# A change to a kernel

A Trainium2 kernel in Tile. Each change is traced through the code before it is run; then its result is given, and at the end why.

## The inputs

From the reference program:

~~~python
kernel_name = 'mk_gnn_resnorm_d1_gnn_r16_4ca5b6'
~~~

The reference program's inputs, by name, type and shape:

~~~text
x: float32 [3125, 768]
src: int32 [53125]
dst: int32 [53125]
edge_type_3: int32 [53125]
L0_gnn_W1: float32 [3, 768, 768]
L0_gnn_q1: float32 [768, 4]
L0_gnn_k1: float32 [768, 4]
L0_gnn_b1: float32 [768]
L0_gnn_W2: float32 [3, 768, 768]
L0_gnn_q2: float32 [768, 1]
L0_gnn_k2: float32 [768, 1]
L0_gnn_b2: float32 [768]
~~~

## The kernel

This version passes the check below. Parts that the changes do not touch are left out, as marked.

~~~python
from contextlib import ExitStack
import concourse.bass as bass
import concourse.tile as tile
from concourse import mybir
from concourse._compat import with_exitstack
from concourse.masks import make_identity
F32 = mybir.dt.float32
F32R = mybir.dt.float32r
F16 = mybir.dt.float16
BF = mybir.dt.bfloat16
I32 = mybir.dt.int32
AF = mybir.ActivationFunctionType
# ... lines 13 to 17 left out
P = 128
# ... lines 19 to 26 left out
SL = 17
# ... lines 28 to 42 left out
):
# ... lines 44 to 47 left out
    NB = (N + P - 1) // P
# ... lines 49 to 52 left out
    H1 = l1["H"]
# ... lines 54 to 62 left out
    V, S, G, T = nc.vector, nc.scalar, nc.gpsimd, nc.tensor
    OOB = float(1 << 20)
    dram = ctx.enter_context(tc.tile_pool(name="fdram", bufs=1, space=DRAM))
    keep = ctx.enter_context(tc.tile_pool(name="keep", bufs=1))
# ... lines 67 to 77 left out
    row = keep.tile([P, P], F32, name="frow")
    G.iota(row, pattern=[[1, P]], base=0, channel_multiplier=0, allow_small_or_imprecise_dtypes=True)
# ... lines 80 to 97 left out
    dl = keep.tile([P, NB, SL + 1], F32, name="fdl")
    rel = keep.tile([P, NB, SL], F32, name="rel")
    pall = keep.tile([P, NB, SL, H1], F32, name="pall")
# ... lines 101 to 110 left out
    class Buffers:
# ... lines 112 to 116 left out
        def __getitem__(self, key):
            t = share[self.at[key]]
            return t if key[0] == "row" else t[:, :D]
# ... lines 120 to 137 left out
    def prepare(work, bank, wide, half):
# ... lines 139 to 157 left out
        V.tensor_scalar(dB, di, BIG, None, op0=ALU.mult)
# ... lines 159 to 165 left out
        V.scalar_tensor_tensor(rx, si, float(R), ti, op0=ALU.mult, op1=ALU.add)
# ... lines 167 to 189 left out
        V.tensor_tensor(junk, dB, win[:, P:ET + P], op=ALU.is_equal)
# ... lines 191 to 211 left out
    def split_parts(work, pts, w, name="t"):
        parts = []
        for i, pt in enumerate(pts):
            H, L = (work.tile([P, 2, w if name != "t" else 2 * P], F32R, name=f"{name}{s}{i}",
                              bufs=2 if name == "t" else 1) for s in "HL")
            S.copy(H[:, :, :w], pt[:, :, :w])
# ... lines 218 to 228 left out
    def weights_kq(buf, work, psum, bank, wk, kqs, wH, wL, nodes, more):
# ... lines 230 to 239 left out
        def turn(m):
            raw = [buf["W", 2 * m + c] for c in range(2)]
            pts = transposes(psum, raw)
            for c in range(2):
                i = 2 * m + c
                S.copy(wH[:, i, :D], raw[c])
# ... lines 246 to 248 left out
        def product(m, parts):
# ... lines 250 to 253 left out
            S.copy(sm[:16], pk[:16, :2 * P])
# ... lines 255 to 277 left out
    def nodes_kq(buf, pre, work, psum, bank, wk, kqs, wH, wL, qq, more, edges_ready):
# ... lines 279 to 289 left out
        def product(m, parts):
# ... lines 291 to 294 left out
            S.copy(sm[:48, :w], pk[:48])
            return sm
        def place(m, sm):
# ... lines 298 to 304 left out
            S.copy(g[:, :nb], pb[:, :48 * nb].rearrange("p (c k) -> p c k", c=nb))
# ... lines 306 to 314 left out
        def first(i):
            g, i = divmod(i, 3)
            r, c = divmod(g, 2)
            if i == 0 and c == 0:
                buf.want("row", r)
# ... lines 320 to 328 left out
            o = buf["row", r]
            if c == 0:
                G.memset(o.rearrange("p (h f) -> p h f", h=H1)[:, :, F1:CW], 1.0)
            S.copy(o.rearrange("p (h f) -> p h f", h=H1)[:, 2 * c:2 * c + 2, :F1],
                   po.pop(g)[:, :HALF].rearrange("p (h f) -> p h f", h=2))
            if c == 1:
                nc.scalar.dma_start(tab1[:P * R, :].rearrange("(p r) f -> p r f", r=R)[:, r, :], o)
                buf.free("row", r)
# ... lines 337 to 367 left out
    def slot(k):
        return divmod(k - SLF + SL, SL) if k >= SLF else (0, k)
# ... lines 370 to 387 left out
    def at(t, rw, off, ap, s):
        c = t[rw:rw + 1, bass.ds(s + (FRONT + off), 1)]
# ... lines 390 to 419 left out
    def phase1(pre, work, psum, wH, wL, qq):
# ... lines 421 to 439 left out
        def a_index2(b):
            pT = st[b]["pi"]
            c = SL + 1
            V.tensor_scalar(dl[:, b, :], pT[:, c:2 * c], 1.0 / BIG, n_all[:, b:b + 1], op0=ALU.mult,
                            op1=ALU.subtract)
            inv = work.tile([P, SL], F32, name="inv", bufs=2)
            V.tensor_scalar(inv, dl[:, b, :SL], float(P), OOB, op0=ALU.is_ge, op1=ALU.mult)
# ... lines 447 to 453 left out
        def a_next(b):
            s = st[b]
            pT = s["pi"]
            T.matmul(pT[:, 64:65], ident[0:1, 0:1].to_broadcast([1, P]), dl[0:1, b, slots(b):slots(b) + 1],
# ... lines 458 to 464 left out
            V.tensor_scalar(junk, dl[:, b, :SL], own, 0.0, op0=ALU.is_lt, op1=ALU.add, accum_out=s["cnt"])
# ... lines 466 to 487 left out
        def a_q(b):
            s = st[b]
            V.tensor_scalar(s["sT"], s["sT"], cols[:, b:b + 1], None, op0=ALU.is_equal)
            s["oh"] = work.tile([P, SL, R * 3], F32, name="oh", bufs=2)
            V.tensor_tensor(s["oh"], rel[:, b, :, None].to_broadcast([P, SL, R * 3]),
                            rel3.rearrange("p r s -> p (r s)")[:, None, :].to_broadcast([P, SL, R * 3]),
                            op=ALU.is_equal)
# ... lines 495 to 503 left out
        def a_q3(b):
# ... lines 505 to 509 left out
            for c in range(2):
                n = min(hs, SL - c * hs)
                V.tensor_tensor(tq[:, c * hs:c * hs + n],
                                pq[:, c, :n * nq].rearrange("p (j h k) -> p j h k", j=n, h=H1),
                                s["oh"][:, c * hs:c * hs + n, None, :].to_broadcast([P, n, H1, R * 3]), op=ALU.mult)
            s["qe"] = work.tile([P, SL, H1], F32, name="qe", bufs=2)
            V.tensor_reduce(s["qe"], tq, AX.X, ALU.add)
        def a_alpha(b):
# ... lines 518 to 521 left out
            V.scalar_tensor_tensor(s["al"][:, 1:SL + 1, :], a, NEG_SLOPE, a, op0=ALU.mult, op1=ALU.max)
# ... lines 523 to 529 left out
        def a_scan(b):
# ... lines 531 to 538 left out
            S.activation(s["e"], s["e"], AF.Exp)
# ... lines 540 to 542 left out
        def a_put(b):
            V.tensor_copy(pall[:, b].rearrange("p j h -> p (j h)"), st.pop(b)["pa"][:, 3 * P:3 * P + H1 * SL])
# ... lines 545 to 556 left out
        def d_split(b):
            xr, p3 = st.pop(("x", b))
            xT = xt[b].rearrange("p s (c t) n -> p s c (t n)", c=2)
            S.copy(xT[:, 0], p3)
# ... lines 561 to 580 left out
        def d_row(b, r, c):
# ... lines 582 to 586 left out
            S.copy(to, po[:, :HALF].rearrange("p (h f) -> p h f", h=2))
# ... lines 588 to 601 left out
        def w_split(i):
            w = w2.pop(i)
            hl = work.tile([P, 2, D], F32R, name="w2hl", bufs=1)
            S.copy(hl[:, 0, :], w)
            V.tensor_sub(hl[:, 1, :], w, hl[:, 0, :].bitcast(F32))
            for s in range(2):
                j = work.tile([P, D], BF, name="w2j", bufs=1)
                V.scalar_tensor_tensor(j, w, 1.0, kq2[:, s, :], op0=ALU.mult, op1=ALU.mult,
                                       accum_out=wkq2[:, i, s:s + 1])
            nc.sync.dma_start(w2_d[i * P:(i + 1) * P, :].rearrange("p (s f) -> p s f", s=2), hl.bitcast(F32))
        a_index(0)
        a_index2(0)
        for j in range(SLF):
            a_gather(0, j)
        a_next(0)
        a_next2(0)
        a_load(pre, 1)
        q1s = work.tile([P, NB, H1 * R, 3], BF, name="q1s", bufs=1)
        split3([q1s[:, :, :, i] for i in range(3)], qq.rearrange("p b h r -> p b (h r)"), work, [P, NB, H1 * R])
        nc.sync.dma_start(q1_d[:NP, :].rearrange("(b p) k -> p b k", p=P), q1s.rearrange("p b k s -> p b (k s)"))
        nc.sync.dma_start(q1_d[NP:, :], als[0].rearrange("p j h -> p (j h)")[:, :H1 * R * 3 // 2].bitcast(BF))
        d_turn(1)
        d_split(1)
        x_load(pre, 2)
        for b in range(2):
            a_load2(work, b)
        def a_gathers(b):
            for j in range(slots(b)):
                a_gather(b, j)
        def a_loads(b):
            a_load(pre, b)
        def a_loads2(b):
            a_load2(work, b)
        def x_next(b):
            x_load(pre, b)
        GB = NB - 4
        groups = [(b, r, c) for b in range(1, GB) for r in range(R) for c in range(2)]
        groups += [(b, r, c) for r in range(R) for b in range(GB, NB) for c in range(2)]
        ev = {}
        chain = ((-6, a_index), (-6, a_index2), (-5, a_gathers), (-5, a_next), (-4, a_next2))
        for b in range(1, NB):
            for d, f in chain:
                ev.setdefault(6 * b + d + (b == 1), []).append((f, b))
        steps = ((-10, a_loads), (-9, a_loads2), (1, a_q), (2, a_q2),
                 (2, a_window), (3, a_q3), (4, a_alpha), (5, a_max), (6, a_scan), (7, a_back), (8, a_put))
        for b in reversed(range(NB)):
            for d, f in steps:
                d += 2 * (d >= 4 and b < 8) + (b == 2 and d == -10)
                if 6 * b + d >= 0:
                    ev.setdefault(6 * b + d, []).append((f, b))
        ev[6 * NB - 10].append((lambda b: a_last(), 0))
        for b in range(2, GB + 1):
            for d, f, o in ((-8, d_turn, 0), (-7, d_split, 0), (-7, x_next, 1)):
                ev.setdefault(6 * b + d, []).append((f, b + o))
        for n in range(max(ev) + 1):
            for f, b in ev.get(n, ()):
                f(b)
            b, i = divmod(n, 6)
            if n == 2:
                nc.sync.dma_start(share[3][:, :D], x[:P, :])
            if n == 8:
                V.tensor_add(share[4][:, :D], share[3][:, :D], b2r)
                nc.sync.dma_start(xb_d[:P, :], share[4][:, :D])
            m = n - 6 * (GB - 1)
            if m in (1, 3, 5):
                d_turn(GB + 1 + m // 2)
                d_split(GB + 1 + m // 2)
                if m < 5:
                    x_load(pre, GB + 2 + m // 2)
            if m in (9, 17):
                w2s = second_weights(m // 16, wH, wL)
            if 9 <= m < 25:
                next(w2s, None)
            if 2 <= b < 2 + R * DT:
                if i == 0:
                    w_load(b - 2)
                if i == 2:
                    w_split(b - 2)
            if n < len(groups):
                d_group(n, *groups[n])
# ... lines 682 to 687 stand in the diff
        gs = share
        NG = len(gs)
        rows = [work.tile([P, RW], F32, name=f"r2_{i}", bufs=1) for i in range(3)]
        for t in rows:
            V.memset(t[:, D + 2:D + 3], 1.0)
            V.memset(t[:, D + 3:], 0.0)
        st = {}
        blk = {}
        order = range(NB)
        ends2 = ends
        def gather(k):
# ... lines 699 to 713 stand in the diff
            for h in range(H1):
                c = slice(h * CW, (h + 1) * CW)
                S.activation(H[:, c], g[:, c], AF.Copy, scale=pall[:, b, j, h:h + 1])
            sel = work.tile([P, P], F32R, name="sel", bufs=4)
            (V if k % 3 == 0 else G).tensor_scalar(sel, row, dl[:, b, j:j + 1], None, op0=ALU.is_equal)
            st[k] = [sel, H]
        def low(k):
            if whole(k):
                return
            b, j = slot(k)
            g = gs[k % NG]
            H = st[k][1]
            L = work.tile([P, RW], F32R, name="L", bufs=3)
            for h in range(H1):
                c = slice(h * CW, (h + 1) * CW)
                V.scalar_tensor_tensor(L[:, c], g[:, c], pall[:, b, j, h:h + 1], H[:, c].bitcast(F32),
                                       op0=ALU.mult, op1=ALU.subtract)
            st[k].append(L)
        def sums(k):
            b, j = slot(k)
            if j == 0:
                blk[b] = {"acc": psum.tile([P, 2, 512], F32, name="acc", bufs=2)}
            acc = blk[b]["acc"]
            if whole(k):
                sel = st.pop(k)
                for h in range(H1):
                    c = slice(h % 2 * CW, (h % 2 + 1) * CW)
                    T.matmul(acc[:, h // 2, c], sel[:, h], gs[k % NG][:, h * CW:(h + 1) * CW], start=False,
                             stop=(k in ends2), skip_group_check=True)
                return
            sel, H, L = st.pop(k)
            for i, a in enumerate((H, L)):
                for c in range(2):
                    T.matmul(acc[:, c, :HW], sel, a[:, c * HW:(c + 1) * HW], start=(j == 0 and i == 0),
                             stop=(k in ends2 and i == 1), skip_group_check=True)
        def e_y(b):
            s = blk[b]
            acc = s["acc"][:, :, :HW].rearrange("p c (h f) -> p c h f", h=2)
            rz = work.tile([P, 2, 2], F32, name="rz", bufs=2)
            V.tensor_scalar(rz, acc[:, :, :, F1], EPS, None, op0=ALU.add)
            V.reciprocal(rz, rz)
            y = s["y"] = work.tile([P, D], F32, name="y", bufs=1)
            for h in range(H1):
                f = slice(h * F1, (h + 1) * F1)
                V.scalar_tensor_tensor(y[:, f], acc[:, h // 2, h % 2, :F1], rz[:, h // 2, h % 2:h % 2 + 1],
                                       bias1[:, f], op0=ALU.mult, op1=ALU.add)
        def e_x(b):
            s = blk[b]
            s["ey"] = work.tile([P, D], F32, name="ey", bufs=1)
            S.activation(s["ey"], s["y"], AF.Exp)
        def e_h(b):
            s = blk[b]
            V.tensor_scalar(s["ey"], s["ey"], 1.0, -1.0, op0=ALU.min, op1=ALU.add)
            V.scalar_tensor_tensor(s["ey"], s["y"], 0.0, s["ey"], op0=ALU.max, op1=ALU.add)
        def e_t(b):
            s = blk[b]
            pt = psum.tile([P, 2, 512], F32, name="pt", bufs=1)
            s["hT"] = work.tile([P, 2, DT, P], F32R, name="hT", bufs=2)
            for t in range(DT):
                T.transpose(pt[:, t // 3, (t % 3) * P:(t % 3 + 1) * P], s["ey"][:, t * P:(t + 1) * P], ident)
            s["pt"] = pt
        def e_s(b):
            s = blk[b]
            p3 = s["pt"][:, :, :3 * P]
            hT = s["hT"].rearrange("p s (c t) n -> p s c (t n)", c=2)
            S.copy(hT[:, 0], p3)
        def e_s2(b):
            s = blk[b]
            p3 = s["pt"][:, :, :3 * P]
            hT = s["hT"].rearrange("p s (c t) n -> p s c (t n)", c=2)
            V.tensor_sub(hT[:, 1], p3, hT[:, 0].bitcast(F32))
        def d_part(b, r, c, i):
            s = blk[b]
            if i == 0:
                s["po", r, c] = psum.tile([P, 512], F32, name="po", bufs=2)
            po, hT = s["po", r, c], s["hT"]
            wd = HW if c == 0 else HALF
            sl = slice(c * HW, c * HW + wd)
            for t in (2 * i, 2 * i + 1):
                for n, (k, w) in enumerate(((0, wH), (0, wL), (1, wH))):
                    T.matmul(po[:, :wd], hT[:, k, t, :], w[:, r * DT + t, sl], start=(t == 0 and n == 0),
                             stop=(t == DT - 1 and n == 2))
        def d_row(b, r, c):
# ... lines 797 to 800 left out
            S.copy(o[:, c * HW:c * HW + wd], po[:, :wd])
# ... lines 802 to 850 left out
    def phase3(work, psum):
# ... lines 852 to 865 left out
        def gather(k):
            b, j = slot(k)
# ... lines 868 to 883 left out
        def a_spread2(b, i):
            s = blk[b]
            bc, n = s["bc", i]
            S.copy(s["sT"][:, 4 * i * P:4 * i * P + n], bc[:, :n])
        def a_q(b):
            s = blk[b]
            V.tensor_scalar(s["sT"], s["sT"], cols[:, b:b + 1], None, op0=ALU.is_equal)
            s["oh"] = work.tile([P, SL, R * 3], F32, name="oh", bufs=2)
            V.tensor_tensor(s["oh"], rel[:, b, :, None].to_broadcast([P, SL, R * 3]),
                            rel3.rearrange("p r s -> p (r s)")[:, None, :].to_broadcast([P, SL, R * 3]),
                            op=ALU.is_equal)
# ... lines 895 to 907 left out
        def a_alpha(b):
# ... lines 909 to 919 left out
            V.scalar_tensor_tensor(al[:, 1:SL + 1], a, NEG_SLOPE, a, op0=ALU.mult, op1=ALU.max)
# ... lines 921 to 934 left out
        def a_exp(b):
            e = blk[b]["e"]
            S.activation(e, e, AF.Exp)
# ... lines 938 to 940 left out
        def a_put(b):
# ... lines 942 to 945 left out
            V.tensor_scalar(s["np"], s["pa"][:, 3 * P:3 * P + SL], -1.0, None, op0=ALU.mult)
        def whole(k):
            return k % 3 == 0 if late(k) else k * WHOLE[0] % WHOLE[1] < WHOLE[0]
        def late(k):
            return k >= NK - SL
        def high(k):
            b, j = slot(k)
            g = gs[:, k % NG, :]
            p = blk[b]["p"][:, j:j + 1]
            if whole(k):
                sel = work.tile([P, P], F32, name="selp", bufs=4)
                S.activation(sel, row, AF.Abs, bias=dl[:, b, j:j + 1], scale=-1.0)
                S.activation(sel, sel, AF.Relu, bias=p, scale=blk[b]["np"][:, j:j + 1])
                st[k] = [sel, g]
                return
            H = work.tile([P, RW], F32R, name="H", bufs=4)
            S.activation(H, g, AF.Copy, scale=p)
            sel = work.tile([P, P], F32R, name="sel", bufs=4)
            (G if late(k) else V).tensor_scalar(sel, row, dl[:, b, j:j + 1], None, op0=ALU.is_equal)
            st[k] = [sel, H]
        def low(k):
            if whole(k):
                return
            b, j = slot(k)
            g = gs[:, k % NG, :]
            L = work.tile([P, RW], F32R, name="L", bufs=3)
            V.scalar_tensor_tensor(L, g, blk[b]["p"][:, j:j + 1], st[k][1].bitcast(F32), op0=ALU.mult, op1=ALU.subtract)
            st[k].append(L)
        def sums(k):
            b, j = slot(k)
            sel, *parts = st.pop(k)
# ... lines 977 to 979 left out
            for i, a in enumerate(parts):
                for c in range(2):
                    T.matmul(acc[:, c, :HW], sel, a[:, c * HW:(c + 1) * HW], start=(j == 0 and i == 0),
                             stop=(k in ends and i == len(parts) - 1))
        def e_y(b):
# ... lines 985 to 991 left out
            V.scalar_tensor_tensor(yc, acc[:, :, :HALF], rz, yc, op0=ALU.mult, op1=ALU.add)
# ... lines 993 to 1002 left out
        def e_sd(b):
            sd = blk[b]["sd"]
            S.activation(sd, sd, AF.Sqrt)
        def e_low(b):
# ... lines 1007 to 1010 left out
            V.scalar_tensor_tensor(s["low"], s["mv"][:, 0:1], -1.0, sd, op0=ALU.mult, op1=ALU.mult)
        def e_out(b):
            s = blk[b]
            y = s["y"]
            S.activation(y, y, AF.Identity, bias=s["low"], scale=s["sd"])
# ... lines 1016 to 1055 left out
    with tc.manual_schedule():
        with tc.tile_pool(name="share", bufs=1) as pool:
            share = [pool.tile([P, RW], F32, name=f"share{i}") for i in range(9)]
            two = pall.rearrange("p b j h -> p (b j h)")
# ... lines 1060 to 1101 left out
):
# ... lines 1103 to 1106 left out
    NB = (N + P - 1) // P
# ... lines 1108 to 1113 left out
    NS = (E + NB * P) // P + 1
# ... lines 1115 to 1118 left out
    const = ctx.enter_context(tc.tile_pool(name="const", bufs=1))
# ... lines 1120 to 1124 left out
    row = const.tile([P, P], F32, name="row")
    nc.gpsimd.iota(row, pattern=[[1, P]], base=0, channel_multiplier=0,
# ... lines 1127 to 1131 left out
    dl = const.tile([P, NS], F32, name="dl")
# ... lines 1133 to 1164 left out
    def table_rows(ly, work):
        H = ly["H"]
        F = D // H
        rows = [work.tile([P, D + 2 * H], F32, name=f"row{i}", bufs=1) for i in range(3)]
# ... lines 1169 to 1171 left out
    def dense(ly, block, w, rows, tab, qtab, work, psum, before=None):
# ... lines 1173 to 1213 left out
    def count_edges(prep):
# ... lines 1215 to 1228 left out
        nc.vector.scalar_tensor_tensor(erec[:, :, 0], eti, float(NP), srci, op0=ALU.mult, op1=ALU.add)
        nc.vector.scalar_tensor_tensor(erec[:, :, 1], eti, float(NP), dsti, op0=ALU.mult, op1=ALU.add)
        nc.vector.scalar_tensor_tensor(erec[:, :, 2], blk, -float(P), dsti, op0=ALU.mult, op1=ALU.add)
        oh = prep.tile([EP, NB, ET], BF, name="oh")
        nc.vector.tensor_tensor(oh, blk[:, None, :].to_broadcast([EP, NB, ET]),
                                row[:EP, :NB, None].to_broadcast([EP, NB, ET]), op=ALU.is_equal)
# ... lines 1235 to 1245 left out
        nc.vector.tensor_scalar(below, row[:EP, :EP], col[:EP], None, op0=ALU.is_gt)
# ... lines 1247 to 1249 left out
    def place_edges(prep, psum, erec, oh, s, cnt, below, ones):
# ... lines 1251 to 1263 left out
        nc.vector.tensor_scalar(base, start[:EP, :NB], float(P), -1.0, op0=ALU.mult, op1=ALU.add)
# ... lines 1265 to 1275 left out
        to = prep.tile([EP, ET], I32, name="to")
        nc.vector.scalar_tensor_tensor(to, lo, float(NS), hi, op0=ALU.mult, op1=ALU.add)
        scattered = []
        for t in range(ET):
            i = nc.gpsimd.indirect_dma_start(out=rec_d, out_offset=_index(to[:, t:t + 1]),
                                             in_=erec[:, t, :], in_offset=None)
            tc.declare_no_dep(i.ins, group="records", reason="no two edges share a row")
# ... lines 1283 to 1294 left out
        for b in range(NB):
            at, end = start[:, b:b + 1], start[:, b + 1:b + 2]
            nc.vector.scalar_tensor_tensor(sb, ks, at, sb, op0=ALU.is_ge, op1=ALU.add)
            nc.vector.scalar_tensor_tensor(first, ks, at, first, op0=ALU.is_equal, op1=ALU.add)
            nc.vector.scalar_tensor_tensor(last, ks1, end, last, op0=ALU.is_equal, op1=ALU.add)
        nc.vector.tensor_scalar(first, first, -4.0 * BIG, None, op0=ALU.mult)
        nc.vector.tensor_scalar(last, last, -float(NOWHERE), float(NOWHERE), op0=ALU.mult, op1=ALU.add)
        nc.vector.scalar_tensor_tensor(last, sb, float(P), last, op0=ALU.mult, op1=ALU.add)
        nc.vector.tensor_scalar(dest, last, col, None, op0=ALU.add)
        return scattered
    def read_slots(prep, psum, scattered):
        i = nc.gpsimd.dma_start(rec, rec_d.rearrange("(p k) c -> p k c", k=NS))
        whole = mybir.DependencyInfo(mybir.DependencyClass.Sync, mybir.DependencyReason.DATA)
        for j in scattered:
            tc.add_manual_dep(i.ins, j.name, whole, reason="every record is in place")
        nc.vector.tensor_copy(dl, rec[:, :, 2])
        for k0 in range(0, NSP, P):
# ... lines 1312 to 1314 left out
            nc.tensor.transpose(pd[:m, :], dl[:, k0:k0 + m], ident)
# ... lines 1316 to 1320 left out
    def edges(ly, tab, qtab, agg, work, psum):
# ... lines 1322 to 1340 left out
        def scores(k):
# ... lines 1342 to 1344 left out
            nc.vector.scalar_tensor_tensor(al, al, NEG_SLOPE, al, op0=ALU.mult, op1=ALU.max)
            sT = work.tile([P, P], F32, name="sT", bufs=6)
            nc.vector.tensor_scalar(sT, s["drow"], col, None, op0=ALU.is_equal)
            pen = work.tile([P, P], BF, name="pen", bufs=4)
            nc.vector.tensor_scalar(pen, s["drow"], col, -BIG, op0=ALU.not_equal, op1=ALU.mult)
            sel = work.tile([P, P], F32, name="sel", bufs=7)
            nc.vector.tensor_scalar(sel, row, dl[:, k:k + 1], None, op0=ALU.is_equal)
            s.update(al=al, sT=sT, pen=pen, sel=sel)
# ... lines 1353 to 1379 left out
        def weights(k):
# ... lines 1381 to 1386 left out
            for h in range(H):
                nc.scalar.activation(sw[:, h, :], s["sel"], AF.Copy, scale=p[:, h:h + 1])
# ... lines 1389 to 1405 left out
        def gather_up(k):
# ... lines 1407 to 1409 left out
            if H == 1:
                nc.vector.scalar_tensor_tensor(
                    acc.rearrange("p (c f) -> p c f", c=2), old.rearrange("p (c f) -> p c f", c=2), s["sc"],
                    s["po"][:, :, :AW // 2], op0=ALU.mult, op1=ALU.add)
            else:
                c = F + 1
                for h in range(H):
                    nc.vector.scalar_tensor_tensor(
                        acc[:, h * c:(h + 1) * c], old[:, h * c:(h + 1) * c], s["sc"][:, h:h + 1],
                        s["po"][:, h // 2, (h % 2) * c:(h % 2 + 1) * c], op0=ALU.mult, op1=ALU.add)
# ... lines 1420 to 1434 left out
    def per_node(ly, n, a, plus, work):
# ... lines 1436 to 1442 left out
        for h in range(H):
            f = slice(h * F, (h + 1) * F)
            nc.vector.scalar_tensor_tensor(y[:n, f], a3[:n, h, :F], rz[:n, h:h + 1], plus[:n, f],
                                           op0=ALU.mult, op1=ALU.add)
        return y
    def spread_bias(ly, work):
        b = work.tile([P, D], F32, name="bias", bufs=1)
# ... lines 1450 to 1501 left out
    with tc.tile_pool(name="fwork", bufs=3) as work:
        bias2 = spread_bias(l2, work)
        for b in range(NB):
# ... lines 1505 to 1521 left out
            nc.vector.scalar_tensor_tensor(low[:n], mv[:n, 0:1], -1.0, sd[:n], op0=ALU.mult, op1=ALU.mult)
            o = work.tile([P, D], F32, name="o")
            nc.scalar.activation(o[:n], y[:n], AF.Identity, bias=low[:n], scale=sd[:n])
# ... lines 1525 to 1554 left out
~~~

## The check

Each version is built for the chip and then run in the instruction-level simulator with its race detector on. The run must end, and the outputs must be finite and agree with the reference within bounds. A version can fail by a data race, a semaphore race, a deadlock, NaN or inf, wrong values, a read of memory that it has not written, or a refusal by the build. The simulator fills memory that was never written with NaN and refuses most reads of bytes that still belong to an earlier tile. Tile gives a tile its slot at its first write; tiles of one tag take their slots in the order in which the code first writes them, while other ready work may be reordered; a deadlock over slots is found when the kernel is built.

## Change 1, to the kernel above

~~~diff
--- before.py
+++ after.py
@@ -682,6 +682,8 @@
             if 0 < n <= len(groups):
                 d_row(*groups[n - 1])
     def phase2(work, psum, wH, wL):
+        minus = work.tile([P, 2, SL, H1], F32, name="minus", bufs=1)
+        V.tensor_scalar(minus, pall[:, 0:2], -1.0, None, op0=ALU.mult)
         bias1 = work.tile([P, D], F32, name="fbias1", bufs=1)
         nc.sync.dma_start(bias1, l1["b"][None, :].to_broadcast([P, D]))
         last_w2 = second_weights(R - 1, wH, wL)
@@ -699,15 +701,21 @@
             b, j = slot(k)
             gather_rows(gs[k % NG], tab1, b, j)
         def whole(k):
-            return k < 8 and k % 2 == 1
+            return k % 3 if k < 20 else 0
         def high(k):
             b, j = slot(k)
             g = gs[k % NG]
             if whole(k):
                 sel = work.tile([P, H1, P], F32, name="L", bufs=3)
+                if whole(k) == 2:
+                    t = work.tile([P, P], F32, name="off", bufs=2)
+                    S.activation(t, row, AF.Abs, bias=dl[:, b, j:j + 1], scale=-1.0)
                 for h in range(H1):
-                    V.tensor_scalar(sel[:, h], row, dl[:, b, j:j + 1], pall[:, b, j, h:h + 1],
-                                    op0=ALU.is_equal, op1=ALU.mult)
+                    if whole(k) == 2:
+                        S.activation(sel[:, h], t, AF.Relu, bias=pall[:, b, j, h:h + 1], scale=minus[:, b, j, h:h + 1])
+                    else:
+                        V.tensor_scalar(sel[:, h], row, dl[:, b, j:j + 1], pall[:, b, j, h:h + 1],
+                                        op0=ALU.is_equal, op1=ALU.mult)
                 st[k] = sel
                 return
             H = work.tile([P, RW], F32R, name="H", bufs=4)
~~~

### Trace

1. The diff, hunk by hunk.
   - Hunk 1, start of `phase2`: a new SBUF tile `minus`, [128, 2, 17, H1] F32, bufs=1, is written by VectorE as -1 times `pall[:, 0:2]`.
   - Hunk 2a: `whole(k)` changes from odd k below 8 to `k % 3` for k below 20, giving the values 0, 1 or 2.
   - Hunk 2b: value 2 adds a tile `off` (bufs=2) and ScalarE Abs, then one ScalarE Relu per head into `sel[:, h]`. Value 1 keeps the VectorE form.
   - `sel` keeps tag `L`, bufs=3. `sums` and `low` are unchanged in text but take their branches from the new `whole`.

2. Who writes the bytes of `minus`? `a_put` writes `pall[:, b]` in full, `H1 * SL` values per block, from PSUM. `phase2` runs after that in program text, and Tile orders the read behind the write. `minus` is named and written before `high` reads it. Its use is `minus[:, b, j, h:h + 1]`, so b must be 0 or 1. The largest whole k is 19, where `slot` gives divmod(19 - SLF + 17, 17). This is block 1, j = 19 - SLF, for any SLF from 3 to 17. In range.

3. Is the arithmetic of the Relu form right? The Trainium skill's ScalarE page gives func(scale * in + bias). Abs with scale -1 and bias dl gives |dl - row|, which is 0 at the match and at least 1 elsewhere, for integers. Relu with scale -p and bias p gives p at the match and Relu(p - p*d), at most 0 before the clamp, elsewhere. This needs p >= 0. The weights come from an Exp, and phase 3 uses the same formula. A large dl for an out-of-block edge gives a large negative argument, hence 0. The values agree with the is_equal-times-p form.

4. Are the operands legal? Scale and bias are [P, 1] SBUF slices in F32, and input and output are SBUF F32. `minus` and `pall[:, 0:2]` have the same 4-D shape. The matmul of a whole slot takes F32 `sel[:, h]` and F32 `gs`, the types it had before. Nothing here is refused.

5. Space. `minus` is 2*17*4*4 = 544 bytes per partition with H1 = 4, and `off` is 2*512 = 1024 bytes. The growth is about 1.5 KiB. The total cannot be formed from the printed lines.

6. Slots of tag `L`. Slots k with k % 3 == 0 take `L` in `low`, the others in `high`. The order changes from alternating to two `high` allocations per `low` one. If one trip runs high(k), low(k-1), sums(k-2), the first writes run L1, L0, L2, L4, L3, L5. The writes of L4 and L3 need the slots of L0 and L1, freed by sums(0) and sums(1) in earlier trips. At most three live at once. A longer lag could reach four, but the trip order is left out, so no deadlock follows from printed lines.

7. `off` has two buffers. Each is written by Abs and read by the four Relus that follow on the same engine. The next writer is three k later, so there is no cycle. Tile waits for the write before the Relus.

8. The accumulation start. In `sums`, block b gets a new `acc` when j == 0. The non-whole branch issues `start=(j == 0 and i == 0)`; the whole branch issues `start=False` always. Question: can a whole slot be the first of a block?
   - k = 0: `whole(0)` is 0, so block 0 begins with start=True over columns :HW in both banks. k = 1 and 2 then add with start=False, correctly.
   - Before the change the largest whole k was 7, so with SLF above 7 no block's first slot was whole.
   - Block 1 begins at k = SLF, since `slot(SLF)` is divmod(17, 17) = (1, 0). With `pall` and `rel` holding 17 slots per block, SLF is at most 17, below 20. The new range therefore reaches a block's first slot.

9. Values at k = SLF. SLF = 17: 17 % 3 = 2, whole. SLF = 16: 1, whole. SLF = 15: 0, not whole. SLF = 14: 2, whole. SLF = 13: 1, whole. Only a multiple of 3 keeps start=True on block 1. The line that sets SLF is left out, so the step closes only for 15, 12 or 9.

10. If the first slot of block 1 is whole, what happens? `acc` has bufs=2, so block 1 takes a different pair of banks from block 0, and block 0's start=True clears nothing there. By the Trainium skill's PSUM page a matmul without `first_mm` adds where the has_written bit is set and overwrites where it is clear, and the bits persist until a later `first_mm` on that bank and quadrant. Phase 1's matmuls and transposes used PSUM earlier, so some columns they touched can hold stale data with set bits. The four head matmuls would add onto them. Later slots of block 1 have j > 0, so no start=True follows within that block. The stale part would go through `e_y` into numerator and denominator and produce finite wrong rows for block 1.

11. Could the simulator instead report a read of an earlier tile's bytes? An accumulating matmul does not read through an engine operand, and the written bits are followed, so wrong values are the more natural first sign; a refusal is less likely.

12. Other blocks: block 2 begins at SLF + 17, which is at least 20 for any SLF from 3, so `whole` is 0 and start=True holds. `stop` is only a flag at the end and is unaffected.

13. Weighing. The Relu selection, `minus` and the operands hold. The deciding place is block 1's first slot at k = SLF, where the whole branch never starts the accumulation. SLF is not printed; most values up to 17 make that slot whole, a multiple of 3 does not. The forecast leans to wrong values in block 1, with a pass remaining quite possible.

Verdict before the run: it gives wrong values (chance of passing: 42 in 100).

### Result

The version read memory that it had not written, or went out of bounds.

~~~text
RuntimeError: Attempt to read data for psum tensor acc_8795 (id: 320) accessed memory that's potentially conflicting with
  - px_7627 (line 552, id: 288)
~~~

## Trying a fix

Step 10 names the fault: likely `acc_8795` (id 320) is block 1's tile, whose whole first slot adds with `start=False` over bytes of phase 1's `px_7627` (line 552, id 288). Keeping slot j = 0 out of `whole` lets the other branch start all columns.

~~~diff
--- before.py
+++ after.py
@@ -702,5 +702,5 @@
             gather_rows(gs[k % NG], tab1, b, j)
         def whole(k):
-            return k % 3 if k < 20 else 0
+            return k % 3 if k < 20 and slot(k)[1] else 0
         def high(k):
             b, j = slot(k)
~~~

Block 1 now begins with the split branch, which issues `start=True` over `:HW` in both banks before any adding matmul. `high`, `low` and `sums` all ask the same `whole`, and every other slot keeps its new form. No space is added. One slot moves its `L` write from `high` to `low`, as in the steady state, so a slot deadlock is unlikely. Hidden value errors in the Relu form remain a small risk. Chance of passing: 90 in 100.

The patched version passed the check.

The pass confirms that keeping a block's first slot out of `whole` cures the fault in the simulator; the patched version was not run on a chip. The line that sets `SLF` is left out and the message names no block. Still, the two versions can differ only at a first slot of a later block with k below 20, since `whole(0)` was 0 already; had `k % 3` been 0 there, they would be the same program. So the differing results show that such a slot was whole, and by `slot` it is block 1's, k = `SLF`. The patch gives up the whole form at that slot. Another place to mend is the whole branch of `sums`, with a start on each bank's first head at j == 0; that was not tried.

## Why change 1 failed

The first matmul into each bank of a fresh accumulation tile must start the group, unless the tile was zeroed first; otherwise an add there takes in the old contents of the bank wherever the written bits are set. The rule comes from the PSUM page and from the check's refusal of reads of an earlier tile's bytes. Before the change, `k < 8 and k % 2 == 1` kept slot 0 out, and block 1's first slot too for any `SLF` that is even or above 7.

On a chip the PSUM page says a matmul without `first_mm` accumulates where an earlier matmul left the bit set. Old contents of the bank would enter block 1's sums, giving finite wrong values with no error (not run).

The trace in hindsight. Steps 8 to 10 reached the right place. Step 11 went wrong: "An accumulating matmul does not read through an engine operand, and the written bits are followed, so wrong values are the more natural first sign". It assumed that accumulation does not count as a read. The check says the simulator "refuses most reads of bytes that still belong to an earlier tile", and adding to PSUM needs the old value, so such an add into a new `acc` over an earlier tile's bank is refused before any wrong sum can reach an output.

Step 9 lists 15, 12 or 9 as the safe `SLF` values; 6 and 3 are multiples of 3 as well. For this check, the finite wrong rows of step 10 and the lean to wrong values in step 13 rest on the same assumption as step 11.

To carry over. When a change widens which slots take a branch that accumulates with `start=False`, check that the first slot of every accumulation tile still takes a branch that starts it, or that the tile is zeroed first; an accumulate into a fresh PSUM tile, where the written bits are still set, counts as a read of the earlier tile's bytes.
